# A change to a kernel

A Trainium2 kernel in Tile for eight cores. Each change is traced through the code before it is run; then its result is given, and at the end why.

## The inputs

From the reference program:

~~~python
kernel_name = 'mk_adj_resnorm_d1_adj_1024_871dae'
_drawn_inputs = setup_float32
def setup_float32(seed: int = 0):
    np.random.seed(seed)
    _w = jnp.asarray
    def _rec_inputs():
        import jax
        import jax.numpy as jnp
        _gk = jax.random.key(0)
        x = -0.0002928 + 1 * jax.random.normal(jax.random.fold_in(_gk, 1), (4096, 1024), jnp.float32)
        _a = jax.random.bernoulli(jax.random.fold_in(_gk, 2), 0.00195312, (4096, 4096))
        _af = _a.astype(jnp.float32)
        adj = _af
        return x, adj
    x, adj = _rec_inputs()
    def _L0_gnn_setup():
        import jax, jax.numpy as jnp
        import numpy as np
        N = 4096
        D_IN = 1024
        H = 16
        DH = D_IN // H
        ALPHA = 0.2
        MASK_VAL = -65500.0
        key = jax.random.key(0)
        ks = jax.random.split(key, 7)
        x = jax.random.normal(ks[0], (N, D_IN), dtype=jnp.float32)
        adj = jax.random.randint(ks[1], (N, N), 0, 2).astype(jnp.float32)
        s = 1.0 / np.sqrt(D_IN)
        W_seq = jax.random.normal(ks[2], (D_IN, D_IN), dtype=jnp.float32) * s
        a1 = jax.random.normal(ks[3], (DH,), dtype=jnp.float32) / np.sqrt(DH)
        a2 = jax.random.normal(ks[4], (DH,), dtype=jnp.float32) / np.sqrt(DH)
        W_out = jax.random.normal(ks[5], (D_IN, D_IN), dtype=jnp.float32) * s
        b_out = jax.random.normal(ks[6], (D_IN,), dtype=jnp.float32) * 0.01
        return {'x': x, 'adj': adj, 'W_seq': W_seq, 'a1': a1, 'a2': a2, 'W_out': W_out, 'b_out': b_out}
    _L0_gnn_all = _L0_gnn_setup()
    _L0_gnn_in = {k: v for k, v in _L0_gnn_all.items() if k in ('W_seq', 'a1', 'a2', 'W_out', 'b_out', )}
    del _L0_gnn_all
    return {
        "x": x,
        "adj": adj,
        "L0_gnn_W_seq": _L0_gnn_in["W_seq"],
        "L0_gnn_a1": _L0_gnn_in["a1"],
        "L0_gnn_a2": _L0_gnn_in["a2"],
        "L0_gnn_W_out": _L0_gnn_in["W_out"],
        "L0_gnn_b_out": _L0_gnn_in["b_out"],
    }
def setup_float32(seed=0):
    import zlib
    import numpy as np
    out = dict(_drawn_inputs(seed))
    spreads = {}
    factors = {'L0_gnn_b_out': 6.668}
    for name, (base, spread) in spreads.items():
        noise = np.random.default_rng([zlib.crc32(name.encode()), seed]).standard_normal(out[name].shape)
        drawn = base * np.exp(spread * noise) if base else spread * noise
        out[name] = jnp.asarray(drawn.astype(out[name].dtype))
    for name, factor in factors.items():
        out[name] = (out[name] * factor).astype(out[name].dtype)
    return out
def setup_inputs():
    return {k: jnp.asarray(v).astype(jnp.bfloat16) for k, v in setup_float32(0).items()}
~~~

## The kernel

This version passes the check below.

~~~python
from collections import deque
import concourse.bass as bass
from concourse import mybir
from concourse.masks import make_identity
from concourse.replica_groups import get_cc_xor_peer_info
ALU = mybir.AluOpType
ACTF = mybir.ActivationFunctionType
AX = mybir.AxisListType
BF = mybir.dt.bfloat16
F32 = mybir.dt.float32
F16 = mybir.dt.float16
U32 = mybir.dt.uint32
U16 = mybir.dt.uint16
N, D, H, DH = 4096, 1024, 16, 64
RT = 4
ET = 9
K = 32
F = D + 2 * H
ALPHA = 0.2
GROUPS = [list(range(8))]
def input_shard_spec():
    r = ("core_a", "core_b", "hbm")
    return {"x": (r, None), "adj": (r, None)}
def _rank0_route(arm):
    rank = arm.logical % 8
    peer = get_cc_xor_peer_info(arm.logical, rank, node_id_4=arm.node_id_4)
    route = dict(pid=peer.peer_pid, routing_id=peer.peer_routing_id, dma_engine_mask=peer.peer_dma_mask)
    return rank, route
def _arrivals_at_rank0():
    return sum(bin(get_cc_xor_peer_info(r, r, node_id_4=0).peer_dma_mask).count("1") for r in range(1, 8))
def kernel(tc, ins, outs):
    nc = tc.nc
    x, adj = ins["x"], ins["adj"]
    w_seq, w_out = ins["L0_gnn_W_seq"], ins["L0_gnn_W_out"]
    a1, a2, b_out = ins["L0_gnn_a1"], ins["L0_gnn_a2"], ins["L0_gnn_b_out"]
    out = outs[0]
    table = nc.dram_tensor("seq_table", [8, 512, F], U16)
    table_rows = table[:, :, :].flatten().rearrange("(a b) -> a b", b=F)
    lands = [nc.dram_tensor(f"land{t}", [8, 128, D], BF) for t in range(RT)]
    on0 = nc.sync.partition_id() == 0
    ET_ = mybir.EngineType
    ordered = {ET_.PE, ET_.Activation, ET_.DVE, ET_.Pool}
    with (
        tc.sbuf_pool(name="const", bufs=1) as cp,
        tc.sbuf_pool(name="work", bufs=1) as wp,
        tc.psum_pool(name="big", bufs=3) as pb,
        tc.psum_pool(name="small", bufs=2) as ps,
        tc.manual_schedule(engines=ordered),
    ):
        nc.scalar.preload_act_table_set("natural_log_exp_and_others")
        xt = [cp.tile([128, D], BF, name=f"x{t}") for t in range(RT)]
        wseq = wp.tile([128, 8, D], BF, name="wseq", tag="b16", bufs=2)
        WT = wp.tile([128, 8, 8, 128], BF, name="WT", tag="b16", bufs=2)
        ad = [wp.tile([128, N], BF, name=f"ad{t}", tag="b8", bufs=10) for t in range(RT)]
        wv = w_seq[:, :].rearrange("(k p) n -> p k n", p=128)
        def load_x(t):
            nc.sync.dma_start(out=xt[t][:], in_=x[t * 128:(t + 1) * 128, :])
        def load_adj(t):
            nc.sync.dma_start(out=ad[t][:], in_=adj[t * 128:(t + 1) * 128, :])
        acol = cp.tile([128, 2], BF, name="acol")
        load_adj(0)
        load_x(0)
        for q in range(4):
            nc.sync.dma_start(out=wseq[:, 2 * q:2 * q + 2, :], in_=wv[:, 2 * q:2 * q + 2, :])
            if q == 0:
                for i, av in enumerate((a1, a2)):
                    for hh in range(2):
                        nc.sync.dma_start(out=acol[hh * DH:(hh + 1) * DH, i:i + 1], in_=av[:].unsqueeze(1))
        for t in range(1, RT):
            load_x(t)
        for t in range(1, RT):
            load_adj(t)
        bo = cp.tile([2, D], BF, name="bo")
        nc.vector.memset(bo[:], 1.0)
        nc.scalar.dma_start(out=bo[0:1, :], in_=b_out[:].unsqueeze(0))
        ident = cp.tile([128, 128], BF, name="ident")
        make_identity(nc, ident[:])
        ablk = cp.tile([128, 2, 2], BF, name="ablk")
        nc.vector.memset(ablk[:], 0.0)
        seg_iota = cp.tile([128, 256], BF, name="seg_iota")
        nc.gpsimd.iota(seg_iota[:], [[1, 256]], base=1, channel_multiplier=0, allow_small_or_imprecise_dtypes=True)
        seg_base = cp.tile([128, 16, 8], F32, name="seg_base")
        nc.gpsimd.iota(seg_base[:], [[256, 16], [0, 8]], base=0, channel_multiplier=0, allow_small_or_imprecise_dtypes=True)
        upper = cp.tile([128, 128], BF, name="upper")
        nc.gpsimd.memset(upper[:], 1.0)
        nc.gpsimd.affine_select(out=upper[:], in_=upper[:], compare_op=ALU.is_gt, fill=0.0, base=0, pattern=[[1, 128]], channel_multiplier=-1)
        iota_e = cp.tile([128, ET * 128], F16, name="iota_e")
        nc.gpsimd.iota(iota_e[:], [[1, ET * 128]], base=0, channel_multiplier=0, allow_small_or_imprecise_dtypes=True)
        iota_k = cp.tile([128, K], F32, name="iota_k")
        nc.gpsimd.iota(iota_k[:], [[1, K]], base=0, channel_multiplier=0, allow_small_or_imprecise_dtypes=True)
        epos = cp.tile([128, ET], F32, name="epos")
        nc.gpsimd.iota(epos[:], [[128, ET]], base=0, channel_multiplier=1, allow_small_or_imprecise_dtypes=True)
        ones_r = cp.tile([2, 128], BF, name="ones_r")
        nc.vector.memset(ones_r[:], 1.0)
        ones32 = cp.tile([32, 128], F32, name="ones32")
        nc.vector.memset(ones32[:], 1.0)
        identf = cp.tile([128, 128], F32, name="identf")
        nc.vector.tensor_copy(identf[:], ident[:])
        V = cp.tile([128, RT, K + 1 + H], F32, name="V")
        mine = cp.tile([128, RT, F], U16, name="mine")
        s2v = mine[:, :, D:F].bitcast(F32)
        s2own = cp.tile([128, RT, H], F32, name="s2own")
        s2all = cp.tile([128, 8, RT, H], F32, name="s2all")
        wa = cp.tile([128, 8, 2, 8, 2], BF, name="wa")
        wout = wp.tile([128, 8, D], BF, name="wout", tag="b16", bufs=2)
        xT = [None] * RT
        def x_transpose(t):
            pt = ps.tile([128, 8, 128], BF, name="sm")
            for k in range(8):
                nc.tensor.transpose(pt[:, k, :], xt[t][:, k * 128:(k + 1) * 128], ident[:])
            xT[t] = wp.tile([128, 8, 128], BF, name=f"xT{t}")
            nc.scalar.copy(xT[t][:], pt[:])
        def fold_scores(fill):
            pwa = ps.tile([128, 8, 8, 2, 2], F32, name="sm")
            for g in range(4):
                pt = pb.tile([128, 2, 8, 128], BF, name="mm")
                for kk in range(2):
                    for c in range(8):
                        nc.tensor.transpose(pt[:, kk, c, :], wseq[:, 2 * g + kk, c * 128:(c + 1) * 128], ident[:])
                nc.scalar.copy(WT[:, 2 * g, :, :], pt[:, 0, :, :])
                nc.scalar.copy(WT[:, 2 * g + 1, :, :], pt[:, 1, :, :])
                if g:
                    fold_mm(pwa, g - 1)
            project_seq(0)
            fold_mm(pwa, 3)
            fill(4)
            for q in range(2):
                nc.vector.tensor_copy(wa[:, :, q, :, :], pwa[:, :, :, q, :])
        def fold_mm(pwa, g):
            for k in (2 * g, 2 * g + 1):
                for c in range(8):
                    nc.tensor.matmul(pwa[:, k, c, :, :].rearrange("p a b -> p (a b)"), WT[:, k, c, :], ablk[:].rearrange("p a b -> p (a b)"), start=True, stop=True)
        def project_seq(t):
            sq = pb.tile([128, D], F32, name="mm")
            for k in range(8):
                for hf in range(2):
                    nc.tensor.matmul(sq[:, hf * 512:(hf + 1) * 512], xT[t][:, k, :], wseq[:, k, hf * 512:(hf + 1) * 512], start=(k == 0), stop=(k == 7))
            dst = mine[:, t, 0:D].bitcast(BF)
            nc.scalar.copy(dst.rearrange("p (d h) -> p h d", h=H), sq[:].rearrange("p (h d) -> p h d", h=H))
        def project_scores(t):
            sp = ps.tile([128, 2, H], F32, name="sm")
            for k in range(8):
                nc.tensor.matmul(sp[:].rearrange("p a b -> p (a b)"), xT[t][:, k, :], wa[:, k, :, :, :].rearrange("p q c b -> p (q c b)"), start=(k == 0), stop=(k == 7))
            nc.scalar.copy(s2v[:, t, :], sp[:, 1, :])
            nc.scalar.copy(s2own[:, t, :], sp[:, 1, :])
            nc.scalar.copy(V[:, t, K + 1:], sp[:, 0, :])
        st = [dict() for _ in range(RT)]
        s1e = [cp.tile([128, ET, H], F32, name=f"s1e{t}") for t in range(RT)]
        jidx = [cp.tile([128, ET], U32, name=f"ji{t}") for t in range(RT)]
        onehot = [cp.tile([128, ET, 128], BF, name=f"oh{t}") for t in range(RT)]
        def encode(t, eng, lo=0, hi=16):
            e3 = ad[t][:].rearrange("p (s c) -> p s c", s=16)[:, lo:hi, :]
            eng.tensor_tensor(e3, e3, seg_iota[:].unsqueeze(1).to_broadcast([128, hi - lo, 256]), ALU.mult)
        def segment(t, s):
            if s == 0:
                st[t]["sl"] = wp.tile([128, 16, 8], F32, name="sl", bufs=2)
            nc.vector.max(st[t]["sl"][:, s, :], ad[t][:, s * 256:(s + 1) * 256])
        def slots(t):
            sl = st[t]["sl"]
            mk = wp.tile([128, 16, 8], F32, name="mk", bufs=2)
            deg = wp.tile([128, 1], F32, name="deg", bufs=2)
            degb = wp.tile([128, 1], BF, name="degb", bufs=2)
            half = wp.tile([128, 1], F32, name="half", bufs=2)
            nc.vector.tensor_scalar(mk[:], sl[:], 0.0, None, ALU.is_gt)
            yield 1
            nc.vector.tensor_reduce(deg[:], mk[:].rearrange("p a b -> p (a b)"), AX.X, ALU.add)
            nc.vector.tensor_tensor(mk[:], mk[:], seg_base[:], ALU.mult)
            nc.vector.tensor_copy(degb[:], deg[:])
            nc.vector.tensor_tensor(sl[:], sl[:], mk[:], ALU.add)
            nc.vector.tensor_scalar(half[:], deg[:], 0.5, -0.5, ALU.mult, ALU.add)
            st[t].update(degb=degb, half=half)
            yield 1
            cur = sl[:].rearrange("p a b -> p (a b)")
            for r in range(K // 8):
                nc.vector.max(V[:, t, 8 * r:8 * r + 8], cur)
                yield 1
                if r < K // 8 - 1:
                    nx = wp.tile([128, 128], F32, name="nx", bufs=4)
                    nc.vector.match_replace(nx[:], V[:, t, 8 * r:8 * r + 8], cur, 0.0)
                    cur = nx[:]
                    yield 1
        def ranges(t):
            half = st[t]["half"]
            po = ps.tile([128, 512], F32, name="sm")
            nc.tensor.matmul(po[:, 0:1], upper[:], st[t]["degb"][:], start=True, stop=True)
            yield 1
            nmid = wp.tile([128, 1], F32, name="nmid", bufs=2)
            nc.vector.scalar_tensor_tensor(nmid[:], po[:, 0:1], -1.0, half[:], ALU.mult, ALU.subtract)
            nc.vector.tensor_copy(V[:, t, K:K + 1], po[:, 0:1])
            dist = wp.tile([128, ET * 128], F16, name="dist", bufs=2)
            nc.scalar.activation(dist[:], iota_e[:], ACTF.Abs, bias=nmid[:])
            vh = wp.tile([128, 2, K + 1 + H], BF, name="vh", bufs=2)
            yield 1
            nc.vector.tensor_copy(vh[:, 0, :], V[:, t, :])
            yield 1
            nc.vector.tensor_tensor(vh[:, 1, :], V[:, t, :], vh[:, 0, :], ALU.subtract)
            yield 3
            OT = wp.tile([128, ET, 128], BF, name="OT", bufs=2)
            nc.vector.tensor_scalar(OT[:].rearrange("p a b -> p (a b)"), dist[:], half[:], None, ALU.is_le)
            st[t].update(OT=OT, vh=vh)
        def spread(t):
            OT, vh = st[t]["OT"], st[t]["vh"]
            ev = ps.tile([128, ET, K + 1 + H], F32, name="sm")
            for e in range(ET):
                for q in range(2):
                    nc.tensor.matmul(ev[:, e, :], OT[:, e, :], vh[:, q, :], start=(q == 0), stop=(q == 1))
            pt = pb.tile([128, 2048], BF, name="mm")
            for e in range(ET):
                nc.tensor.transpose(pt[:, e * 128:(e + 1) * 128], OT[:, e, :], ident[:])
            nc.scalar.copy(s1e[t][:], ev[:, :, K + 1:])
            nc.scalar.copy(onehot[t][:].rearrange("p a b -> p (a b)"), pt[:, 0:ET * 128])
            st[t]["ev"] = ev
            yield 5
        def pick(t):
            ev = st[t]["ev"]
            ke = wp.tile([128, ET], F32, name="ke", bufs=2)
            nc.vector.tensor_tensor(ke[:], epos[:], ev[:, :, K], ALU.subtract)
            yield 1
            sel = wp.tile([128, ET, K], F32, name="sel", bufs=2)
            nc.vector.tensor_tensor(sel[:], iota_k[:].unsqueeze(1).to_broadcast([128, ET, K]), ke[:].unsqueeze(2).to_broadcast([128, ET, K]), ALU.is_equal)
            yield 1
            nc.vector.tensor_tensor(sel[:], sel[:], ev[:, :, 0:K], ALU.mult)
            yield 1
            jf = wp.tile([128, ET], F32, name="jf", bufs=2)
            nc.vector.tensor_reduce(jf[:], sel[:], AX.X, ALU.add)
            yield 1
            nc.vector.tensor_scalar(jidx[t][:], jf[:], 1.0, 0.0, ALU.subtract, ALU.max)
        mbc = cp.tile([128, 2 * H], F32, name="mbc")
        def score_range():
            mm2 = wp.tile([128, 2, H], F32, name="mm2")
            s2r = s2all[:].rearrange("p r t h -> p h (r t)")
            nc.vector.tensor_reduce(mm2[:, 1, :], s2r, AX.X, ALU.min)
            nc.vector.tensor_reduce(mm2[:, 0, :], s2r, AX.X, ALU.max)
            nc.vector.tensor_scalar(mm2[:, 1, :], mm2[:, 1, :], -1.0, None, ALU.mult)
            pm = ps.tile([32, 128], F32, name="sm")
            nc.tensor.transpose(pm[:], mm2[:].rearrange("p a b -> p (a b)"), identf[:])
            yield 3
            mx = wp.tile([32, 1], F32, name="mx")
            nc.vector.tensor_reduce(mx[:], pm[:], AX.X, ALU.max)
            yield 1
            dg = wp.tile([32, 32], F32, name="dg")
            nc.vector.tensor_scalar(dg[:], identf[0:32, 0:32], mx[:], None, ALU.mult)
            pm2 = ps.tile([128, 32], F32, name="sm")
            nc.tensor.matmul(pm2[:], ones32[:], dg[:], start=True, stop=True)
            yield 3
            nc.vector.tensor_copy(mbc[:], pm2[:])
        CH = 3
        def gathers(t):
            gs = []
            for c in range(ET // CH):
                G = wp.tile([128, CH, F], U16, name="G", tag="b8", bufs=10)
                for q in range(CH):
                    e = CH * c + q
                    nc.gpsimd.indirect_dma_start(G[:, q, :], None, table_rows, bass.IndirectOffsetOnAxis(ap=jidx[t][:, e:e + 1], axis=0), bounds_check=N - 1, oob_is_err=False)
                gs.append(G)
            st[t]["gs"] = gs
        def weigh(t, parts=1):
            u = wp.tile([128, ET, H], F32, name="u", bufs=2)
            lm = wp.tile([128, ET, H], F32, name="lm", bufs=2)
            w = wp.tile([128, ET, H], BF, name="w", bufs=3)
            st[t]["w"] = w
            nc.vector.tensor_tensor(lm[:], s1e[t][:], mbc[:, 0:H].unsqueeze(1).to_broadcast([128, ET, H]), ALU.add)
            nc.vector.scalar_tensor_tensor(lm[:], lm[:], ALPHA, lm[:], ALU.mult, ALU.max)
            for p in range(parts):
                for c in range(p * 3 // parts, (p + 1) * 3 // parts):
                    cs = slice(CH * c, CH * c + CH)
                    nc.vector.tensor_tensor(u[:, cs, :], st[t]["gs"][c][:, :, D:F].bitcast(F32), s1e[t][:, cs, :], ALU.add)
                ps_ = slice(p * ET // parts, (p + 1) * ET // parts)
                yield 1
                nc.vector.scalar_tensor_tensor(u[:, ps_, :], u[:, ps_, :], ALPHA, u[:, ps_, :], ALU.mult, ALU.max)
                yield 1
                nc.vector.tensor_tensor(u[:, ps_, :], u[:, ps_, :], lm[:, ps_, :], ALU.subtract)
                nc.scalar.activation(w[:, ps_, :], u[:, ps_, :], ACTF.Exp)
                yield 2
        def attend(t, e):
            if e == 0:
                st[t]["acc"] = pb.tile([128, D], F32, name="mm")
                st[t]["den"] = ps.tile([128, H], F32, name="sm")
            acc, den, w, G = st[t]["acc"], st[t]["den"], st[t]["w"], st[t]["gs"][e // CH]
            q = e % CH
            gv = G[:, q, 0:D].bitcast(BF).rearrange("p (d h) -> p d h", h=H)
            nc.vector.tensor_tensor(gv, gv, w[:, e, :].unsqueeze(1).to_broadcast([128, DH, H]), ALU.mult)
            for hf in range(2):
                nc.tensor.matmul(acc[:, hf * 512:(hf + 1) * 512], onehot[t][:, e, :], G[:, q, hf * 512:(hf + 1) * 512].bitcast(BF), start=(e == 0), stop=(e == ET - 1))
            nc.tensor.matmul(den[:], onehot[t][:, e, :], w[:, e, :], start=(e == 0), stop=(e == ET - 1))
        def normalize(t):
            rd = wp.tile([128, H], F32, name="rd", bufs=2)
            nc.vector.tensor_scalar(rd[:], st[t]["den"][:], 1e-30, None, ALU.max)
            nc.vector.reciprocal(rd[:], rd[:])
            hid = wp.tile([128, D], BF, name="hid", bufs=2)
            nc.vector.tensor_tensor(hid[:].rearrange("p (h d) -> p d h", h=H), st[t]["acc"][:].rearrange("p (d h) -> p d h", h=H), rd[:].unsqueeze(1).to_broadcast([128, DH, H]), ALU.mult)
            pt = ps.tile([128, 8, 128], BF, name="sm")
            for k in range(8):
                nc.tensor.transpose(pt[:, k, :], hid[:, k * 128:(k + 1) * 128], ident[:])
            hT = wp.tile([128, 8, 128], BF, name="hT", bufs=2)
            nc.scalar.copy(hT[:], pt[:])
            st[t]["hT"] = hT
        def outproj(t, parts):
            hT = st[t]["hT"]
            po = pb.tile([128, D], F32, name="mm")
            neg = wp.tile([128, D], F32, name="neg")
            ex = wp.tile([128, D], BF, name="ex", bufs=2)
            for p in range(parts):
                for k in range(8):
                    for hf in range(2)[p * 2 // parts:(p + 1) * 2 // parts]:
                        nc.tensor.matmul(po[:, hf * 512:(hf + 1) * 512], hT[:, k, :], wout[:, k, hf * 512:(hf + 1) * 512], start=(k == 0), stop=False)
                for hf in range(2)[p * 2 // parts:(p + 1) * 2 // parts]:
                    nc.tensor.matmul(po[:, hf * 512:(hf + 1) * 512], ones_r[:], bo[:, hf * 512:(hf + 1) * 512], start=False, stop=True)
                sl = slice(p * D // parts, (p + 1) * D // parts)
                nc.scalar.activation(neg[:, sl], po[:, sl], ACTF.Relu, scale=-1.0, bias=1.0)
                nc.scalar.activation(ex[:, sl], neg[:, sl], ACTF.Exp, scale=-1.0)
            st[t].update(po=po, ex=ex)
        def residual(t, parts=1):
            po, ex = st[t]["po"], st[t]["ex"]
            y = wp.tile([128, D], BF, name="y", bufs=2)
            sm = wp.tile([128, 6], F32, name="sm6", bufs=2)
            for p in range(parts):
                sl = slice(p * D // parts, (p + 1) * D // parts)
                nc.vector.tensor_tensor(y[:, sl], po[:, sl], ex[:, sl], ALU.max)
                nc.vector.scalar_tensor_tensor(y[:, sl], y[:, sl], 1.0, xt[t][:, sl], ALU.mult, ALU.add, accum_out=sm[:, 4 + p:5 + p])
            if parts == 2:
                nc.vector.tensor_tensor(sm[:, 4:5], sm[:, 4:5], sm[:, 5:6], ALU.add)
            nc.vector.tensor_scalar(sm[:, 1:2], sm[:, 4:5], -1.0 / D, None, ALU.mult)
            nc.scalar.activation(ex[:], y[:], ACTF.Square, bias=sm[:, 1:2], accum_out=sm[:, 2:3])
            st[t].update(y=y, sm=sm)
        def variance(t):
            sm = st[t]["sm"]
            nc.vector.tensor_scalar(sm[:, 2:3], sm[:, 2:3], 1.0 / D, 1e-5, ALU.mult, ALU.add)
            nc.scalar.activation(sm[:, 2:3], sm[:, 2:3], ACTF.Ln)
            nc.scalar.activation(sm[:, 3:4], sm[:, 2:3], ACTF.Exp, scale=-0.5)
        def scale(t):
            y, sm = st[t]["y"], st[t]["sm"]
            o = wp.tile([128, D], BF, name="o", bufs=3)
            nc.vector.tensor_scalar(o[:], y[:], sm[:, 1:2], sm[:, 3:4], ALU.add, ALU.mult)
            st[t]["o"] = o
        with tc.collective(replica_groups=GROUPS, shared_outs=[table[:, :, :], s2all[:]], sems=RT + 1) as cc:
            def send(t):
                return cc.remote_dma_broadcast_einops(table[:, t * 128:(t + 1) * 128, :], mine[:, t, :], remote_sem=cc.sems[t], repeat="R p f -> S R p f")
            fillers = deque()
            def fill(n):
                for _ in range(n):
                    if fillers:
                        fillers.popleft()()
            def run(*stages):
                for stage in stages:
                    for n in stage:
                        fill(n)
            def queue_tile(t, enc):
                if enc:
                    for lo in range(0, 16, 4):
                        fillers.append(lambda lo=lo: encode(t, nc.vector, lo, lo + 4))
                for q in range(16):
                    fillers.append(lambda q=q: segment(t, q))
            def project(t):
                project_seq(t)
                project_scores(t)
            x_transpose(0)
            queue_tile(0, True)
            fill(4)
            for hh in range(2):
                nc.vector.tensor_copy(ablk[hh * DH:(hh + 1) * DH, :, hh], acol[hh * DH:(hh + 1) * DH, :])
            fill(99)
            run(slots(0))
            queue_tile(1, True)
            fold_scores(fill)
            project_scores(0)
            inc = send(0)
            for t in range(1, RT):
                x_transpose(t)
            project(1)
            send(1)
            encode(3, nc.gpsimd, 0, 4)
            encode(3, nc.gpsimd, 4, 8)
            project(2)
            send(2)
            encode(3, nc.gpsimd, 8, 12)
            project(3)
            inc2 = cc.remote_dma_broadcast_einops(s2all[:].rearrange("p r t h -> p r (t h)"), s2own[:].rearrange("p t h -> p (t h)"), remote_sem=cc.sems[RT], repeat="R p f -> S p R f")
            send(3)
            encode(3, nc.gpsimd, 12, 16)
            fill(99)
            queue_tile(2, True)
            run(slots(1))
            fill(99)
            queue_tile(3, False)
            run(ranges(0), spread(0), pick(0), slots(2), ranges(1))
            cc.wait_inc(cc.sems[RT], inc2, acquire=[s2all[:]])
            run(spread(1), pick(1))
            fill(99)
            rng = score_range()
            fillers.extend([lambda: next(rng, None)] * 4)
            run(slots(3))
            fill(99)
            fillers.append(lambda: None)
            for t in range(RT):
                cc.wait_inc(cc.sems[t], inc, acquire=[table[:, t * 128:(t + 1) * 128, :]])
        arrivals = _arrivals_at_rank0()
        out_v = out[:, :].rearrange("(r t p) f -> t r p f", t=RT, p=128)
        gathers(0)
        gathers(1)
        nc.gpsimd.dma_start(out=wout[:], in_=w_out[:, :].rearrange("(k p) n -> p k n", p=128))
        with tc.collective(replica_groups=GROUPS, shared_outs=[l[:, :, :] for l in lands], sems=RT) as cc:
            def ship(t):
                o = st[t]["o"]
                for arm in tc.SwitchCoreId([mybir.EngineType.Pool], n=128):
                    rank, route = _rank0_route(arm)
                    if rank:
                        cc.remote_dma(lands[t][rank, :, :], o[:], remote_sem=cc.sems[t], **route)
                    elif t == 0:
                        cc.wait_entry_barrier(synchronizes=[lands[t][:, :, :]])
                nc.sync.dma_start(out=out_v[t][0], in_=o[:], cond=on0, cond_hint=True)
            def store(t):
                for arm in tc.SwitchCoreId([mybir.EngineType.Pool], n=128):
                    if arm.logical % 8 == 0:
                        cc.wait_inc(cc.sems[t], arrivals, acquire=[lands[t][:, :, :]])
                nc.sync.dma_start(out=out_v[t][1:8], in_=lands[t][1:8, :, :], cond=on0, cond_hint=True)
            attends = deque(lambda e=e: attend(0, e) for e in range(ET))
            first = weigh(0, 3)
            next(first)
            def start_weigh():
                next(first, None)
            def start_attend():
                attends.popleft()()
            fillers.extend([start_weigh, start_weigh] + [start_weigh, start_attend, start_weigh, start_attend, start_weigh, start_attend] * 2 + [start_attend] * 3)
            run(ranges(2), spread(2), pick(2))
            gathers(2)
            run(ranges(3), spread(3), pick(3))
            gathers(3)
            fill(99)
            run(weigh(1))
            for e in range(2):
                attend(1, e)
            normalize(0)
            for e in range(2, ET):
                attend(1, e)
            run(weigh(2))
            outproj(0, 1)
            for t in range(1, RT + 1):
                def edges(lo, hi):
                    if t + 1 < RT:
                        for e in range(lo, hi):
                            attend(t + 1, e)
                edges(0, 2)
                if t < RT:
                    normalize(t)
                if t == RT - 1:
                    outproj(t - 1, 1)
                edges(2, 5)
                residual(t - 1, 2 if t == RT else 1)
                edges(5, 7)
                variance(t - 1)
                edges(7, 9)
                scale(t - 1)
                if t > 1:
                    store(t - 2)
                ship(t - 1)
                if t + 2 < RT:
                    run(weigh(t + 2))
                if t < RT and t != RT - 2:
                    outproj(t, 2 if t == RT - 1 else 1)
            store(RT - 1)
~~~

## The check

Each version is built for the chip and then run in the instruction-level simulator with its race detector on. The run must end, and the outputs must be finite and agree with the reference within bounds. A version can fail by a data race, a semaphore race, a deadlock, NaN or inf, wrong values, a read of memory that it has not written, or a refusal by the build. The simulator fills memory that was never written with NaN and refuses most reads of bytes that still belong to an earlier tile. Tile gives a tile its slot at its first write; tiles of one tag take their slots in the order in which the code first writes them, while other ready work may be reordered; a deadlock over slots is found when the kernel is built. The race detector takes semaphore waits and drains, with what follows from them, as order. Queue order serves between TensorE's matmuls and transposes, except in the row-tile case below; on another engine it does not order a compute instruction's write after an earlier compute instruction's read, whatever the distance. It also counts as data races, when nothing orders them, two engines on one PSUM bank and 32-partition quadrant, reads included; two matmuls from different row tiles of one tiling mode into one bank and quadrant; and two Pool instructions in which different Q7 cores both read or both write the same 16 partitions, the cores being counted from each operand's start partition. A wait on an engine's compute instruction covers its earlier compute instructions. Most reads of SBUF or PSUM bytes last written under another tensor's name are refused, padding included.

## Change 1, to the kernel above

~~~diff
--- before.py
+++ after.py
@@ -27,7 +27,7 @@
     route = dict(pid=peer.peer_pid, routing_id=peer.peer_routing_id, dma_engine_mask=peer.peer_dma_mask)
     return rank, route
 def _arrivals_at_rank0():
-    return sum(bin(get_cc_xor_peer_info(r, r, node_id_4=0).peer_dma_mask).count("1") for r in range(1, 8))
+    return [bin(get_cc_xor_peer_info(r, r, node_id_4=0).peer_dma_mask).count("1") for r in range(1, 8)]
 def kernel(tc, ins, outs):
     nc = tc.nc
     x, adj = ins["x"], ins["adj"]
@@ -158,9 +158,9 @@
         def slots(t):
             sl = st[t]["sl"]
             mk = wp.tile([128, 16, 8], F32, name="mk", bufs=2)
-            deg = wp.tile([128, 1], F32, name="deg", bufs=2)
-            degb = wp.tile([128, 1], BF, name="degb", bufs=2)
-            half = wp.tile([128, 1], F32, name="half", bufs=2)
+            deg = wp.tile([128, 1], F32, name="deg", bufs=4)
+            degb = wp.tile([128, 1], BF, name="degb", bufs=4)
+            half = wp.tile([128, 1], F32, name="half", bufs=4)
             nc.vector.tensor_scalar(mk[:], sl[:], 0.0, None, ALU.is_gt)
             yield 1
             nc.vector.tensor_reduce(deg[:], mk[:].rearrange("p a b -> p (a b)"), AX.X, ALU.add)
@@ -184,7 +184,7 @@
             po = ps.tile([128, 512], F32, name="sm")
             nc.tensor.matmul(po[:, 0:1], upper[:], st[t]["degb"][:], start=True, stop=True)
             yield 1
-            nmid = wp.tile([128, 1], F32, name="nmid", bufs=2)
+            nmid = wp.tile([128, 1], F32, name="nmid", bufs=4)
             nc.vector.scalar_tensor_tensor(nmid[:], po[:, 0:1], -1.0, half[:], ALU.mult, ALU.subtract)
             nc.vector.tensor_copy(V[:, t, K:K + 1], po[:, 0:1])
             dist = wp.tile([128, ET * 128], F16, name="dist", bufs=2)
@@ -297,26 +297,29 @@
             st[t]["hT"] = hT
         def outproj(t, parts):
             hT = st[t]["hT"]
-            po = pb.tile([128, D], F32, name="mm")
             neg = wp.tile([128, D], F32, name="neg")
             ex = wp.tile([128, D], BF, name="ex", bufs=2)
+            n = D // parts
+            pos = []
             for p in range(parts):
+                po = pb.tile([128, n], F32, name="mm")
+                pos.append(po)
                 for k in range(8):
-                    for hf in range(2)[p * 2 // parts:(p + 1) * 2 // parts]:
-                        nc.tensor.matmul(po[:, hf * 512:(hf + 1) * 512], hT[:, k, :], wout[:, k, hf * 512:(hf + 1) * 512], start=(k == 0), stop=False)
-                for hf in range(2)[p * 2 // parts:(p + 1) * 2 // parts]:
-                    nc.tensor.matmul(po[:, hf * 512:(hf + 1) * 512], ones_r[:], bo[:, hf * 512:(hf + 1) * 512], start=False, stop=True)
-                sl = slice(p * D // parts, (p + 1) * D // parts)
-                nc.scalar.activation(neg[:, sl], po[:, sl], ACTF.Relu, scale=-1.0, bias=1.0)
+                    for q in range(0, n, 512):
+                        nc.tensor.matmul(po[:, q:q + 512], hT[:, k, :], wout[:, k, p * n + q:p * n + q + 512], start=(k == 0), stop=False)
+                for q in range(0, n, 512):
+                    nc.tensor.matmul(po[:, q:q + 512], ones_r[:], bo[:, p * n + q:p * n + q + 512], start=False, stop=True)
+                sl = slice(p * n, (p + 1) * n)
+                nc.scalar.activation(neg[:, sl], po[:], ACTF.Relu, scale=-1.0, bias=1.0)
                 nc.scalar.activation(ex[:, sl], neg[:, sl], ACTF.Exp, scale=-1.0)
-            st[t].update(po=po, ex=ex)
+            st[t].update(po=pos, ex=ex)
         def residual(t, parts=1):
             po, ex = st[t]["po"], st[t]["ex"]
             y = wp.tile([128, D], BF, name="y", bufs=2)
             sm = wp.tile([128, 6], F32, name="sm6", bufs=2)
             for p in range(parts):
                 sl = slice(p * D // parts, (p + 1) * D // parts)
-                nc.vector.tensor_tensor(y[:, sl], po[:, sl], ex[:, sl], ALU.max)
+                nc.vector.tensor_tensor(y[:, sl], po[p][:], ex[:, sl], ALU.max)
                 nc.vector.scalar_tensor_tensor(y[:, sl], y[:, sl], 1.0, xt[t][:, sl], ALU.mult, ALU.add, accum_out=sm[:, 4 + p:5 + p])
             if parts == 2:
                 nc.vector.tensor_tensor(sm[:, 4:5], sm[:, 4:5], sm[:, 5:6], ALU.add)
@@ -345,9 +348,18 @@
                 for stage in stages:
                     for n in stage:
                         fill(n)
+            def merge(*stages):
+                live = list(stages)
+                while live:
+                    for stage in list(live):
+                        n = next(stage, None)
+                        if n is None:
+                            live.remove(stage)
+                        else:
+                            yield n - 1
             def queue_tile(t, enc):
                 if enc:
-                    for lo in range(0, 16, 4):
+                    for lo in range(8 if t == 3 else 0, 16, 4):
                         fillers.append(lambda lo=lo: encode(t, nc.vector, lo, lo + 4))
                 for q in range(16):
                     fillers.append(lambda q=q: segment(t, q))
@@ -365,33 +377,30 @@
             fold_scores(fill)
             project_scores(0)
             inc = send(0)
+            encode(3, nc.gpsimd, 0, 8)
             for t in range(1, RT):
                 x_transpose(t)
             project(1)
             send(1)
-            encode(3, nc.gpsimd, 0, 4)
-            encode(3, nc.gpsimd, 4, 8)
             project(2)
             send(2)
-            encode(3, nc.gpsimd, 8, 12)
             project(3)
             inc2 = cc.remote_dma_broadcast_einops(s2all[:].rearrange("p r t h -> p r (t h)"), s2own[:].rearrange("p t h -> p (t h)"), remote_sem=cc.sems[RT], repeat="R p f -> S p R f")
             send(3)
-            encode(3, nc.gpsimd, 12, 16)
             fill(99)
             queue_tile(2, True)
             run(slots(1))
             fill(99)
-            queue_tile(3, False)
-            run(ranges(0), spread(0), pick(0), slots(2), ranges(1))
+            queue_tile(3, True)
+            run(slots(2), ranges(0), spread(0), pick(0))
+            run(ranges(1), spread(1), pick(1))
+            fill(99)
+            run(slots(3), merge(ranges(2), ranges(3)), spread(2))
             cc.wait_inc(cc.sems[RT], inc2, acquire=[s2all[:]])
-            run(spread(1), pick(1))
-            fill(99)
             rng = score_range()
             fillers.extend([lambda: next(rng, None)] * 4)
-            run(slots(3))
+            run(merge(pick(2), spread(3)), pick(3))
             fill(99)
-            fillers.append(lambda: None)
             for t in range(RT):
                 cc.wait_inc(cc.sems[t], inc, acquire=[table[:, t * 128:(t + 1) * 128, :]])
         arrivals = _arrivals_at_rank0()
@@ -399,34 +408,34 @@
         gathers(0)
         gathers(1)
         nc.gpsimd.dma_start(out=wout[:], in_=w_out[:, :].rearrange("(k p) n -> p k n", p=128))
-        with tc.collective(replica_groups=GROUPS, shared_outs=[l[:, :, :] for l in lands], sems=RT) as cc:
+        with tc.collective(replica_groups=GROUPS, shared_outs=[l[:, :, :] for l in lands], sems=RT + 6) as cc:
             def ship(t):
                 o = st[t]["o"]
                 for arm in tc.SwitchCoreId([mybir.EngineType.Pool], n=128):
                     rank, route = _rank0_route(arm)
                     if rank:
-                        cc.remote_dma(lands[t][rank, :, :], o[:], remote_sem=cc.sems[t], **route)
+                        cc.remote_dma(lands[t][rank, :, :], o[:], remote_sem=cc.sems[t + rank - 1 if t == RT - 1 else t], **route)
                     elif t == 0:
                         cc.wait_entry_barrier(synchronizes=[lands[t][:, :, :]])
                 nc.sync.dma_start(out=out_v[t][0], in_=o[:], cond=on0, cond_hint=True)
             def store(t):
-                for arm in tc.SwitchCoreId([mybir.EngineType.Pool], n=128):
-                    if arm.logical % 8 == 0:
-                        cc.wait_inc(cc.sems[t], arrivals, acquire=[lands[t][:, :, :]])
-                nc.sync.dma_start(out=out_v[t][1:8], in_=lands[t][1:8, :, :], cond=on0, cond_hint=True)
+                if t < RT - 1:
+                    for arm in tc.SwitchCoreId([mybir.EngineType.Pool], n=128):
+                        if arm.logical % 8 == 0:
+                            cc.wait_inc(cc.sems[t], sum(arrivals), acquire=[lands[t][:, :, :]])
+                    nc.sync.dma_start(out=out_v[t][1:8], in_=lands[t][1:8, :, :], cond=on0, cond_hint=True)
+                else:
+                    for r in range(1, 8):
+                        for arm in tc.SwitchCoreId([mybir.EngineType.Pool], n=128):
+                            if arm.logical % 8 == 0:
+                                cc.wait_inc(cc.sems[t + r - 1], arrivals[r - 1], acquire=[lands[t][r, :, :]])
+                        nc.sync.dma_start(out=out_v[t][r], in_=lands[t][r, :, :], cond=on0, cond_hint=True)
             attends = deque(lambda e=e: attend(0, e) for e in range(ET))
-            first = weigh(0, 3)
-            next(first)
-            def start_weigh():
-                next(first, None)
-            def start_attend():
+            run(weigh(0, 3))
+            while attends:
                 attends.popleft()()
-            fillers.extend([start_weigh, start_weigh] + [start_weigh, start_attend, start_weigh, start_attend, start_weigh, start_attend] * 2 + [start_attend] * 3)
-            run(ranges(2), spread(2), pick(2))
             gathers(2)
-            run(ranges(3), spread(3), pick(3))
             gathers(3)
-            fill(99)
             run(weigh(1))
             for e in range(2):
                 attend(1, e)
~~~

### Trace

1. The hunks, in order.
 - `_arrivals_at_rank0` returns a list of seven counts, not their sum.
 - `deg`, `degb`, `half`, `nmid`: `bufs` 2 to 4 (SBUF).
 - `outproj`: one PSUM tile `po` per part, tag "mm", shape [128, n]; `residual` reads `po[p][:]`.
 - New `merge` generator; `queue_tile` encodes segments 8 to 15 of tile 3 on the Vector engine.
 - The first collective is reordered: Pool encodes segments 0 to 8 of `ad[3]` once; slots, ranges, spread and pick of tiles 2 and 3 move in, partly merged; `score_range` becomes filler inside `merge(pick(2), spread(3))`. Tag "sm" (two slots) is involved.
 - Second collective: `RT + 6` semaphores, per-rank waits and stores for tile 3.
 - `weigh(0, 3)` and the attends of tile 0 run straight, before `gathers(2)` and `gathers(3)`.

2. Space. Four tags gain two 32-byte slots each: 256 bytes. The "const" tiles add up to 39584 bytes. "work": b16 32768, b8 81920, xT 8192, sl and mk 2048, the four small tags 512, nx 2048, dist 4608, vh 448, OT 4608, ke/sel/jf 2560, mm2/mx/dg 288, u and lm 2304, w 864, rd 128, hid and hT 8192, neg 4096, ex 4096, y 4096, sm6 64, o 6144; that is 169984. Together 209568 bytes. The Trainium skill's SBUF page leaves about 208 KiB, 212992 bytes. It fits by about 3,200 bytes, before anything the collective helper may take, which is not printed.

3. Does the split `po` agree with `residual`? `outproj(3, 2)` makes two tiles of 512 fp32, one bank each; columns of `wout` run 0..511 and 512..1023. `residual(3, 2)` at t=4 reads `po[0]`, `po[1]`. For tiles 0 to 2, n is 1024, q takes 0 and 512, and `residual(.., 1)` reads `po[0][:]` over `sl` = 0..1024. Tag "mm" has three slots; at the end of trip t=3 `acc` of tile 3 has been read by `normalize(3)` and `po` of tile 2 by `residual(2)`, so two slots are available. This closes.

4. Is `ad[3]` encoded exactly once? Pool: `encode(3, nc.gpsimd, 0, 8)`. Vector: `range(8 if t == 3 else 0, 16, 4)` gives 8 and 12. The union is 0..16 without overlap. The segments queue after both vector encodes, and all 18 fillers are consumed before `slots(3)`, since `fill(99)` stands after `pick(1)`. `sl` of tile 3 takes the slot of tile 1, last read in `slots(1)`, which precedes. Closed.

5. Slots in `merge(ranges(2), ranges(3))`. Tag "sm" lives in `tc.psum_pool(name="small", bufs=2)`. "mm" at 4 KiB times three takes six banks, and the PSUM page gives eight, so there are only two "sm" slots, call them A and B. Before this merge, `po` and `ev` of tile 1 were fully read: `ranges(1)` and `pick(1)` are traced to the end. Round 1: PE writes `po` of tile 2 in one slot, A, and `po` of tile 3 in B. Round 2: the Vector engine reads both (`nmid`, `V` copy). Rounds 3 and 4 write `vh` for 2 and 3; round 5 writes `OT` for 2 and 3. `dist`, `vh` and `OT` have two slots each, whose former users (tiles 0 and 1) have finished readers earlier in the order. `half` and `degb` of tiles 2 and 3 coexist within four slots. Then `spread(2)` puts `ev` of tile 2 in A, as `po` of tile 2 has been read. No cycle here.

6. What is in the filler queue at the next merge? It was empty after `fill(99)`; `spread(2)` yields 5 and finds nothing. Then
 `fillers.extend([lambda: next(rng, None)] * 4)`
 puts four steps of `score_range` in it, followed by `run(merge(pick(2), spread(3)), pick(3))`.

7. Trace of that merge, round 1.
 - `pick(2)` runs to its first yield: only `ke` is traced, reading `ev[:, :, K]`. It yields 1, `merge` yields 0, `fill(0)` does nothing.
 - `spread(3)` runs: `ev` of tile 3 takes B (`po` of tile 3 was read in step 5). Its transposes and ACT copies follow. It yields 5, `merge` yields 4, `fill(4)` pops all four `rng` steps.
 - Step one of `rng`: three reductions and the negation, then `pm = ps.tile([32, 128], F32, name="sm")` with `nc.tensor.transpose(pm[:], ...)`.
 - Step two: `nc.vector.tensor_reduce(mx[:], pm[:], AX.X, ALU.max)`.
 - Steps three and four: `dg`, the `pm2` matmul, `tensor_copy(mbc[:], pm2[:])`.
 Only in round 2 does `pick(2)` go on, with `sel` and, in round 3, `nc.vector.tensor_tensor(sel[:], sel[:], ev[:, :, 0:K], ALU.mult)`.

8. Can `pm` get a slot? A holds `ev` of tile 2, whose last reader is that `mult`. B holds `ev` of tile 3, whose readers in `pick(3)` come later still. A third tile of "sm" at that point must wait for A at the earliest. A is released after the `mult` of `pick(2)`. The `mult` stands on the Vector queue behind the `mx` reduction. The `mx` reduction needs the PE transpose into `pm`. The PE transpose needs A. That is a closed cycle.

9. Might the scheduler move the `mult` ahead? The whole body is under `tc.manual_schedule(engines=ordered)`, and `ordered` names `ET_.PE` and `ET_.DVE`, so both follow the order of the code. The Trainium skill's PSUM page also calls VectorE's queue strict FIFO, so the hardware would not rescue it. Would a different tag free `pm`? Every tile in this pool carries `name="sm"`, and two banks are all that remain beside "mm". Before the change, `score_range` was filled in during `slots(3)`, after `pick(1)` had ended, when no `ev` was live; the cycle is new.

10. The remaining places. Semaphores of the last stage: index `t + rank - 1` runs 3..9 for tile 3, and ten exist; the waits use `t + r - 1` with `arrivals[r - 1]`, the same pairing, one sender each. Tiles 0 to 2 keep indices 0..2 with `sum(arrivals)`. Entry barrier and `on0` conditions stand as they were. `gathers(3)` takes the slot of `ad[3]` and two of tile 0's `G`; all attends of tile 0 are traced before it, so nothing later is awaited. `mbc` is written before `weigh(0, 3)`. These close.

11. Weighing. The only fault found is the three-tile demand on the two "sm" slots, between PE's `pm` transpose and the in-order Vector queue. It depends on code order alone, not on timing, and is met when slots are assigned, before any simulation. Forecast: the build reports a deadlock over slots.

Verdict before the run: it deadlocks (chance of passing: 4 in 100).

### Result

The version deadlocked.

~~~text
concourse.bass_interp.DeadlockException: Deadlock detected!
Tile sm_861 (needed by I-862, InstMatmult from kernel.py::236) is waiting for a slot of tag 'sm' (without tag= or offset=, a tile's tag is its name) of pool 'small' (bufs=2); all of that tag's slots are held by sm_792, sm_826.
If the tiles on a line above must be live at the same time, raise bufs= for their tag or give some of them another tag.
Core 0, ins I-864, InstTensorReduce from kernel.py::239 deadlocked waiting for instruction I-862, InstMatmult from kernel.py::236 to complete in instruction I-864
Core 0, ins I-866, InstTensorScalarPtr from kernel.py::242 deadlocked waiting for instruction I-864, InstTensorReduce from kernel.py::239 to complete in instruction I-866
Core 0, ins I-868, InstMatmult from kernel.py::244 deadlocked waiting for instruction I-866, InstTensorScalarPtr from kernel.py::242 to complete in instruction I-868
Core 0, ins I-868, InstMatmult from kernel.py::244 deadlocked waiting for instruction I-862, InstMatmult from kernel.py::236 to start in instruction I-868
Core 0, ins I-869, InstTensorCopy from kernel.py::246 deadlocked waiting for instruction I-868, InstMatmult from kernel.py::244 to complete in instruction I-869
Core 0, ins I-869, InstTensorCopy from kernel.py::246 deadlocked waiting for instruction I-862, InstMatmult from kernel.py::236 to start in instruction I-869
Core 0, ins I-869, InstTensorCopy from kernel.py::246 deadlocked waiting for instruction I-866, InstTensorScalarPtr from kernel.py::242 to start in instruction I-869
Core 0, ins I-871, InstTensorTensor from kernel.py::220 deadlocked waiting for instruction I-869, InstTensorCopy from kernel.py::246 to start in instruction I-871
Core 0, ins I-872, InstTensorTensor from kernel.py::222 deadlocked waiting for instruction I-871, InstTensorTensor from kernel.py::220 to complete in instruction I-872
Core 0, ins I-874, InstTensorReduce from kernel.py::225 deadlocked waiting for 
~~~

## Trying a fix

Step 8 found this cycle: sm_861 is pm; sm_792 and sm_826 are the two live ev tiles. I-862 waits for a slot, I-864 for I-862, and pick(2)'s mult I-872 stands behind them. The message is cut at I-874. The repair must queue score_range after that mult.

~~~diff
--- before.py
+++ after.py
@@ -399,6 +399,7 @@
             cc.wait_inc(cc.sems[RT], inc2, acquire=[s2all[:]])
             rng = score_range()
+            run(merge(pick(2), spread(3)))
             fillers.extend([lambda: next(rng, None)] * 4)
-            run(merge(pick(2), spread(3)), pick(3))
+            run(pick(3))
             fill(99)
             for t in range(RT):
~~~

During pick(3) only ev of tile 3 stays live. pm takes the slot of tile 2's ev, whose mult now precedes it; mx reads pm before pm2 needs that slot again. Four yields run all four steps, so mbc precedes weigh(0, 3). No tile or byte is added. The remaining risk is a fault the deadlock hid, chiefly in the ten semaphores and the seven per-rank waits. Chance of passing: 85 in 100.

The patched version passed the check.

The pass agrees with the new order, which the code gives: `merge(pick(2), spread(3))` ends before `score_range` is queued, and the four yields of `pick(3)` trace its four steps. "The repair must queue score_range after that mult" is too strong: by the code, filling it into `run(slots(3))`, ahead of `spread(2)` and with the `cc.wait_inc` on `s2all` placed before it, avoids the cycle too. The patch cures the fault for the check and gives up only the overlap of `score_range` with `merge(pick(2), spread(3))`; the patched version was not run on a chip.

## Why change 1 failed

The deciding rule comes from the code and the message: tag `sm` has `bufs=2` slots, and `tc.manual_schedule(engines=ordered)` keeps PE and DVE in code order, so a slot that a later DVE instruction frees cannot serve a tile for which an earlier DVE instruction waits.

On a chip. The build stops while the instructions are being ordered, so no program exists and nothing reaches a chip.

The trace in hindsight. The forecast before the failing run was right, by the true cause: step 8 decided it, on the filler count of step 7. Step 7 has one false phrase, "three reductions and the negation". Before the transpose `score_range` issues two reductions, a min and a max, and the negation; the third, into `mx`, belongs to step two. Step 1 is also wrong that the slots of tiles 2 and 3 move in: `slots(2)` and `slots(3)` already stood in the first collective, and only `ranges`, `spread` and `pick` of those tiles move. The cycle depends on neither slip. The sums of step 2 recount to 39584, 169984 and 209568 bytes. The failing build got past the slots of step 5, as both `sm` slots are held by the two later `ev` tiles; it stopped before a run could test steps 3, 4 and 10. The patched version keeps what these four steps cover and passed, including the merge of `ranges(2)` and `ranges(3)`, the ten semaphores and the seven per-rank waits.

To carry over. When a generator is used as filler inside a newly merged schedule, count the live tiles of each tag at the point where `fill` pops it. Where a new tile needs a slot that is still held, check that the last use of the tile holding it does not stand behind an instruction that waits for the new tile.
